# A change to a kernel

A Trainium2 kernel in Tile for eight cores. Each change is traced through the code before it is run; then its result is given, and at the end why.

## The inputs

From the reference program:

~~~python
kernel_name = 'mk_conv_seq_d2_conv_nchw512_367a32'
~~~

The reference program's inputs, by name, type and shape, before any split over the cores:

~~~text
x: bfloat16 [8, 512, 32, 32]
L0_conv_gn1_scale: bfloat16 [512]
L0_conv_gn1_bias: bfloat16 [512]
L0_conv_w_qkv: bfloat16 [1536, 512]
L0_conv_b_qkv: bfloat16 [1536]
L0_conv_w_proj: bfloat16 [512, 512]
L0_conv_b_proj: bfloat16 [512]
L0_conv_gn2_scale: bfloat16 [512]
L0_conv_gn2_bias: bfloat16 [512]
L1_conv_v_qkv: bfloat16 [1536, 512]
L1_conv_g_qkv: bfloat16 [1536]
L1_conv_v_out: bfloat16 [512, 512]
L1_conv_g_out: bfloat16 [512]
~~~

## The kernel

This version passes the check below.

~~~python
import ml_dtypes
import numpy as np
from concourse import mybir
from concourse.libnrt import (
    PhysicalAddress,
    get_dma_mask_from_physical,
    logical_to_physical_core_id,
)
import concourse.bass as bass
BF = mybir.dt.bfloat16
F32 = mybir.dt.float32
ACTF = mybir.ActivationFunctionType
ALU = mybir.AluOpType
AX = mybir.AxisListType
ENG = mybir.EngineType
GROUPS8 = [list(range(8))]
RT2 = 2.0 ** -0.5
ALL = ("core_a", "core_b", "hbm")
QB = 2
def input_shard_spec():
    return {
        "x": (ALL, None, None, None),
        "L0_conv_w_proj": (ALL, None),
        "L1_conv_v_out": (ALL, None),
        "L1_conv_g_out": (ALL,),
    }
def kernel(tc, ins, outs):
    nc = tc.nc
    te, ve, se, ge, sy = nc.tensor, nc.vector, nc.scalar, nc.gpsimd, nc.sync
    out = outs[0]
    se.preload_act_table_set("natural_log_exp_and_others")
    ident_d = nc.inline_tensor(np.eye(128, dtype=ml_dtypes.bfloat16), "ident_c")
    bd = np.kron(np.eye(8), np.full((16, 16), 1.0 / 16.0)).astype(np.float32)
    bd_d = nc.inline_tensor(bd, "bdiag_c")
    from contextlib import ExitStack
    st = ExitStack()
    cp = st.enter_context(tc.sbuf_pool(name="persist", bufs=1))
    ps = st.enter_context(tc.psum_pool(name="psum", bufs=1))
    def ps_s(shape=(128, 2, 512), dt=F32, name="pss"):
        return ps.tile(list(shape), dt, name=name, tag="S", bufs=3)
    def ps_mm(shape=(128, 512), dt=F32, name="psmm"):
        return ps.tile(list(shape), dt, name=name, tag="mm", bufs=2)
    xb = cp.tile([128, 4, 1024], BF, name="xb")
    xv = ins["x"][:, :, :, :].rearrange("b (m p) h w -> p (b m) (h w)", p=128)
    wn = cp.tile([128, 4, 3, 512], BF, name="wn", tag="P", bufs=4)
    wv = ins["L0_conv_w_qkv"][:, :].rearrange(
        "(p two s j) c -> two p j s c", two=2, s=3, j=64
    )
    prow = cp.tile([20, 128], BF, name="prow")
    prow2 = cp.tile([25, 128], BF, name="prow2")
    ge.memset(prow2[:], 0.0)
    def rows(eng, t, name, off, n):
        eng.dma_start(out=t[off : off + n, :], in_=ins[name][:].rearrange("(m p) -> m p", p=128))
    def load_wn(eng, p):
        for two in range(2):
            eng.dma_start(out=wn[two * 64 : two * 64 + 64, p], in_=wv[two, p])
    ident = cp.tile([128, 128], BF, name="ident")
    sy.dma_start(out=xb[:, 0], in_=xv[:, 0])
    se.dma_start(out=ident[:], in_=ident_d[:, :])
    sy.dma_start(out=xb[:, 1], in_=xv[:, 1])
    rows(se, prow, "L0_conv_gn1_scale", 0, 4)
    sy.dma_start(out=xb[:, 2], in_=xv[:, 2])
    rows(se, prow, "L0_conv_gn1_bias", 4, 4)
    sy.dma_start(out=xb[:, 3], in_=xv[:, 3])
    bqv = ins["L0_conv_b_qkv"][:].rearrange("(p two s j) -> two p s j", two=2, s=3, j=64)
    for two in range(2):
        se.dma_start(out=prow[8:20, two * 64 : two * 64 + 64], in_=bqv[two])
    bdiag = cp.tile([128, 128], F32, name="bdiag")
    ge.dma_start(out=bdiag[:], in_=bd_d[:, :])
    load_wn(sy, 0)
    rows(ge, prow2, "L0_conv_b_proj", 0, 4)
    rows(ge, prow2, "L0_conv_gn2_scale", 4, 4)
    rows(ge, prow2, "L0_conv_gn2_bias", 8, 4)
    rows(ge, prow2, "L1_conv_g_qkv", 12, 12)
    ge.dma_start(out=prow2[24:25, 0:64], in_=ins["L1_conv_g_out"][:].rearrange("(a p) -> a p", a=1))
    for p in range(1, 4):
        load_wn(sy, p)
    vq = cp.tile([128, 12, 512], BF, name="vq", tag="vq")
    vqd = ins["L1_conv_v_qkv"][:, :].rearrange("(t p) c -> p t c", p=128)
    for q in range(3):
        sy.dma_start(out=vq[:, 4 * q : 4 * q + 4], in_=vqd[:, 4 * q : 4 * q + 4])
    vo = cp.tile([64, 512], BF, name="vo")
    sy.dma_start(out=vo[:], in_=ins["L1_conv_v_out"][:, :])
    wp = cp.tile([64, 512], BF, name="wp")
    sy.dma_start(out=wp[:], in_=ins["L0_conv_w_proj"][:, :])
    vsl = cp.tile([128, 12, 64], BF, name="vsl")
    pid = sy.partition_id()
    with nc.allow_non_contiguous_dma("column share"):
        sy.dma_start(out=vsl[:], in_=vqd[:, :, bass.ds(pid * 64, 64)])
    eps = cp.tile([128, 1], F32, name="eps")
    ge.memset(eps[:], 1e-5)
    tiny = cp.tile([128, 1], F32, name="tiny")
    ge.memset(tiny[:], 1e-30)
    ones = cp.tile([128, 128], BF, name="ones")
    ge.memset(ones[:], 1.0)
    man = st.enter_context(tc.manual_schedule(engines={ENG.PE}))
    wT = cp.tile([128, 2, 4, 4, 128], BF, name="wT", tag="wT")
    wvT = cp.tile([128, 4, 512], BF, name="wvT", tag="wvT")
    def tr_q(p, s, eng=None):
        pt = ps_mm((128, 4, 128), BF, "ptw")
        for k in range(4):
            te.transpose(pt[:, k], wn[:, p, s, k * 128 : k * 128 + 128], ident[:])
        dst = wT[:, s, p] if s < 2 else wvT[:, :, p * 128 : p * 128 + 128]
        if eng == "act":
            se.copy(dst, pt[:])
        else:
            ve.tensor_copy(dst, pt[:])
    wz = cp.tile([128, 512], BF, name="wz", tag="own")
    ve.memset(wz[:], 0.0)
    def warm(n):
        pw = ps_mm(name="pwarm")
        for _ in range(n):
            te.matmul(pw[:], wz[:, 0:128], wz[:], start=True, stop=True)
    warm(12)
    tr_q(0, 1, "act")
    tr_q(0, 0, "act")
    prm = cp.tile([128, 20], F32, name="prm")
    ptp = ps_mm((128, 20), BF, "ptprm")
    te.transpose(ptp[:], prow[:], ident[0:20, 0:20])
    ve.tensor_copy(prm[:], ptp[:])
    prm2 = cp.tile([128, 25], F32, name="prm2")
    def tr_prm2():
        ptp = ps_mm((128, 25), BF, "ptprm")
        te.transpose(ptp[:], prow2[:], ident[0:25, 0:25])
        ve.tensor_copy(prm2[:], ptp[:])
    def bq(p, s):
        return prm[:, 8 + 3 * p + s : 9 + 3 * p + s]
    def gn_affine(sts, gamma, beta, tag, shift=None):
        n = len(sts)
        pg = ps_mm((128, 4, 2), F32, "pg")
        for i, s_ in enumerate(sts):
            te.matmul(
                pg[:].rearrange("p m s -> p (m s)"),
                bdiag[:],
                s_[:].rearrange("p m s -> p (m s)"),
                start=(i == 0),
                stop=(i == n - 1),
            )
        gm = cp.tile([128, 4, 2], F32, name="gm" + tag)
        ve.tensor_scalar(gm[:], pg[:], 1.0 / n, None, op0=ALU.mult)
        var = cp.tile([128, 4], F32, name="var" + tag)
        ve.tensor_mul(var[:], gm[:, :, 0], gm[:, :, 0])
        ve.tensor_sub(var[:], gm[:, :, 1], var[:])
        rs = cp.tile([128, 4], F32, name="rs" + tag)
        se.activation(rs[:], var[:], ACTF.Ln, bias=eps[:])
        se.activation(rs[:], rs[:], ACTF.Exp, scale=-0.5)
        if shift is not None:
            ve.tensor_sub(gm[:, :, 0], gm[:, :, 0], shift)
        a = cp.tile([128, 4], F32, name="ga" + tag)
        ve.tensor_mul(a[:], rs[:], gamma)
        b = cp.tile([128, 4], F32, name="gb" + tag)
        ve.tensor_mul(b[:], gm[:, :, 0], a[:])
        ve.tensor_sub(b[:], beta, b[:])
        return a, b
    def bn_finish(bst_m, st2_m, shift=None):
        mv = cp.tile([128, 2], F32, name="mv", tag="mv", bufs=4)
        ve.bn_aggr(mv[:], bst_m)
        if shift is None:
            ve.tensor_copy(st2_m[:, 0:1], mv[:, 0:1])
        else:
            ve.tensor_add(st2_m[:, 0:1], mv[:, 0:1], shift)
        ve.scalar_tensor_tensor(
            st2_m[:, 1:2], st2_m[:, 0:1], st2_m[:, 0:1], mv[:, 1:2], op0=ALU.mult, op1=ALU.add
        )
    st2 = cp.tile([128, 4, 2], F32, name="st2a")
    bst = cp.tile([128, 4, 2, 6], F32, name="bsta")
    junk = cp.tile([128, 1024], BF, name="junk", tag="aT")
    se.activation(junk[:], xb[:, 1], ACTF.Copy, scale=1.0 / 1024, accum_out=st2[:, 1, 0:1])
    se.activation(junk[:], xb[:, 1], ACTF.Square, scale=1.0 / 32, accum_out=st2[:, 1, 1:2])
    for m in (0, 2, 3):
        for h in range(2):
            ve.bn_stats(bst[:, m, h], xb[:, m, h * 512 : h * 512 + 512])
        bn_finish(bst[:, m].rearrange("p a b -> p (a b)"), st2[:, m])
    warm(4)
    a1, b1 = gn_affine([st2], prm[:, 0:4], prm[:, 4:8], "1")
    warm(2)
    hn = cp.tile([128, 4, 1024], BF, name="hn", tag="hn")
    for h in range(2):
        for m in (3, 0, 1, 2):
            hs = slice(h * 512, h * 512 + 512)
            if m == 3:
                se.activation(hn[:, m, hs], xb[:, m, hs], ACTF.Identity, bias=b1[:, m : m + 1], scale=a1[:, m : m + 1])
            else:
                ve.tensor_scalar(
                    hn[:, m, hs], xb[:, m, hs], a1[:, m : m + 1], b1[:, m : m + 1], op0=ALU.mult, op1=ALU.add
                )
    qk = cp.tile([128, 2, 4, 1024], BF, name="qk", tag="qk")
    V = cp.tile([128, 8, 8, 65], BF, name="V")
    ge.memset(V[:, :, :, 64:65], 1.0)
    aT = cp.tile([128, 8, 512], BF, name="aT", tag="aT")
    ac = cp.tile([128, 4, 1024], BF, name="ac", tag="ac")
    zall = cp.tile([128, 2, 8, 4], F32, name="zall")
    def proj_qk(s, p, h):
        pm = ps_mm()
        for k in (0, 1, 2, 3):
            te.matmul(
                pm[:], wT[:, s, p, k], hn[:, k, h * 512 : h * 512 + 512],
                start=(k == 0), stop=(k == 3),
            )
        ve.tensor_scalar(
            qk[:, s, p, h * 512 : h * 512 + 512], pm[:], bq(p, s), None, op0=ALU.add
        )
    def proj_v(stile):
        pm = ps_mm()
        for k in range(4):
            te.matmul(
                pm[:], hn[:, k, stile * 128 : stile * 128 + 128], wvT[:, k],
                start=(k == 0), stop=(k == 3),
            )
        ve.tensor_copy(V[:, stile, :, 0:64], pm[:].rearrange("p (h j) -> p h j", j=64))
    Pt = {}
    def unit(half, p, s8):
        if s8 == 0:
            Pt[half, p] = cp.tile([128, 8, 2, 512], BF, name="P", tag="P", bufs=4)
        P = Pt[half, p]
        hs = slice(half * 512, half * 512 + 512)
        S = ps_s()
        for hd in range(2):
            pr = slice(hd * 64, hd * 64 + 64)
            te.matmul(
                S[:, hd], qk[pr, 1, p, s8 * 128 : s8 * 128 + 128], qk[pr, 0, p, hs],
                start=True, stop=True,
            )
        se.activation(P[:, s8], S[:], ACTF.Exp, scale=0.125)
    def attn_v(half, p, hd):
        P = Pt[half, p]
        h = 2 * p + hd
        av = ps_mm((128, 4, 65), name="av")
        for tt in range(4):
            for s8 in range(8):
                te.matmul(
                    av[:, tt], P[:, s8, hd, tt * 128 : tt * 128 + 128], V[:, s8, h],
                    start=(s8 == 0), stop=(s8 == 7),
                )
        ve.tensor_copy(zall[:, half, h], av[:, :, 64])
        rz = cp.tile([128, 4], F32, name="rz", tag="rz", bufs=4)
        ve.reciprocal(rz[:], zall[:, half, h])
        ve.tensor_mul(
            aT[:, half * 4 : half * 4 + 4, h * 64 : h * 64 + 64],
            av[:, :, 0:64],
            rz[:].unsqueeze(2).broadcast_to([128, 4, 64]),
        )
    def a_tr(half, p):
        pt = ps_mm((128, 4, 128), BF, "pta")
        for i in range(4):
            te.transpose(pt[:, i], aT[:, half * 4 + i, p * 128 : p * 128 + 128], ident[:])
        ve.tensor_scalar(
            ac[:, p, half * 512 : half * 512 + 512], pt[:].rearrange("p a b -> p (a b)"),
            bq(p, 2), None, op0=ALU.add,
        )
    every = cp.tile([128, 4, 4, 512], BF, name="every")
    def wcol(kind, k, m):
        return every[:, kind, k, m * 128 : m * 128 + 128]
    o1 = cp.tile([128, 4, 512], BF, name="o1")
    bst2 = cp.tile([128, 4, 2, 6], F32, name="bstb")
    st2h = [cp.tile([128, 4, 2], F32, name=f"st2b{h}") for h in range(2)]
    def proj_mm(pm, half, m, ks):
        for k in ks:
            te.matmul(
                pm, wcol(3, k, m), ac[:, k, half * 512 : half * 512 + 512],
                start=(k == 0), stop=(k == 3),
            )
    def proj_h0(m):
        pm = ps_mm()
        proj_mm(pm[:], 0, m, range(4))
        ve.bn_stats(bst2[:, m, 0], pm[:])
        ve.tensor_copy(o1[:, m], pm[:])
        bn_finish(bst2[:, m, 0], st2h[0][:, m], prm2[:, m : m + 1])
    own = cp.tile([128, 4, 4, 64], BF, name="own", tag="own")
    rw = cp.tile([128, 13], F32, name="rw")
    rw2 = cp.tile([128, 12], F32, name="rw2")
    rqk = cp.tile([128, 4], F32, name="rqk")
    vsg = cp.tile([128, 12, 64], BF, name="vsg")
    bstw = cp.tile([128, 13, 6], F32, name="bstw")
    mvw = cp.tile([128, 13, 2], F32, name="mvw")
    ge.memset(mvw[:], 1.0)
    def fold_st(t):
        if t < 12:
            ve.bn_stats(bstw[:, t], vq[:, t])
            ve.bn_aggr(mvw[:, t], bstw[:, t])
        else:
            ve.bn_stats(bstw[0:64, 12], vo[:])
            ve.bn_aggr(mvw[0:64, 12], bstw[0:64, 12])
    def fold_prep():
        ss = cp.tile([128, 13], F32, name="ssw")
        ve.tensor_mul(ss[:], mvw[:, :, 0], mvw[:, :, 0])
        ve.tensor_add(ss[:], ss[:], mvw[:, :, 1])
        se.activation(rw[:], ss[:], ACTF.Ln, scale=512.0)
        se.activation(rw[:], rw[:], ACTF.Exp, scale=-0.5)
        ve.tensor_mul(rw[:], rw[:], prm2[:, 12:25])
        ve.tensor_scalar(vo[:], vo[:], rw[0:64, 12:13], None, op0=ALU.mult)
        ve.tensor_mul(rw2[:], rw[:, 0:12], rw[:, 0:12])
        ve.tensor_mul(rqk[:], rw[:, 0:4], rw[:, 4:8])
        ve.tensor_mul(vsg[:], vsl[:], rw2[:].unsqueeze(2).broadcast_to([128, 12, 64]))
        ve.tensor_mul(vsl[:, 0:4], vsl[:, 0:4], rqk[:].unsqueeze(2).broadcast_to([128, 4, 64]))
    woT = cp.tile([128, 4, 64], BF, name="woT")
    def fold_tr():
        pt = ps_mm((128, 2, 4, 64), BF, "ptf")
        for k in range(4):
            te.transpose(pt[:, 0, k], vo[:, k * 128 : k * 128 + 128], ident[0:64, 0:64])
            te.transpose(pt[:, 1, k], wp[:, k * 128 : k * 128 + 128], ident[0:64, 0:64])
        ve.tensor_mul(woT[:], pt[:, 0], rw[:, 8:12].unsqueeze(2).broadcast_to([128, 4, 64]))
        ve.tensor_copy(own[:, 3], pt[:, 1])
    def fold_ab():
        pm = ps_mm((128, 2, 4, 64), name="pab")
        for k in range(4):
            ks = slice(k * 128, k * 128 + 128)
            for o in range(4):
                te.matmul(pm[:, 0, k], vq[:, 4 + o, ks], vsl[:, o], start=(o == 0), stop=(o == 3))
        for k in range(4):
            ks = slice(k * 128, k * 128 + 128)
            for o in range(4):
                te.matmul(pm[:, 1, k], vq[:, 8 + o, ks], woT[:, o], start=(o == 0), stop=(o == 3))
        ve.tensor_copy(own[:, 0:2], pm[:])
    def fold_g():
        pm = ps_mm((128, 4, 64), name="pgg")
        for k in range(4):
            ks = slice(k * 128, k * 128 + 128)
            for i, o in enumerate(range(12)):
                te.matmul(pm[:, k], vq[:, o, ks], vsg[:, o], start=(i == 0), stop=(i == 11))
        ve.tensor_copy(own[:, 2], pm[:])
    def fold_gather():
        with tc.collective(replica_groups=GROUPS8, shared_outs=[every[:]], sems=1) as cc:
            (recv,) = cc.sems
            for q in range(2):
                cc.remote_dma_broadcast_einops(
                    every[:, 2 * q : 2 * q + 2].rearrange("p a k (r j) -> p (a k) r j", r=8),
                    own[:, 2 * q : 2 * q + 2].rearrange("p a k j -> p (a k) j"),
                    remote_sem=recv, repeat="R p f j -> S p f R j",
                )
            cc.wait_inc(recv, 32, acquire=[every[:]])
        for k in range(3):
            ve.tensor_scalar(
                every[:, 2, k, 128 * k + 128 :], every[:, 2, k, 128 * k + 128 :], 2.0, None, op0=ALU.mult
            )
    F = {i: [] for i in range(8)}
    def add(i, cost, fn, *a):
        F[i].append((cost, lambda: fn(*a)))
    def add_qk(i, p):
        if p > 0:
            add(i, 0.27, tr_q, p, 1, "act" if p == 1 else None)
            add(i, 0.27, tr_q, p, 0, "act" if p == 1 else None)
        add(i, 1.05, proj_qk, 1, p, 0)
        add(i, 1.05, proj_qk, 0, p, 0)
        add(i, 1.05, proj_qk, 1, p, 1)
    def add_av(i, h, p):
        add(i, 1.05, attn_v, h, p, 0)
        add(i, 1.05, attn_v, h, p, 1)
        return lambda: add(i, 0.27, a_tr, h, p)
    add(0, 1.05, proj_qk, 1, 0, 1)
    add_qk(0, 1)
    for pp in range(4):
        add(0, 0.27, tr_q, pp, 2, "act")
    add(0, 1.05, proj_v, 0)
    add(0, 0.0, tr_prm2)
    for t in range(4):
        add(0, 0.0, fold_st, t)
    add_qk(1, 2)
    for s8 in (1, 2, 3):
        add(1, 1.05, proj_v, s8)
        add(1, 0.0, fold_st, 2 * s8 + 2)
        add(1, 0.0, fold_st, 2 * s8 + 3)
    add_qk(2, 3)
    for s8 in (4, 5, 6):
        add(2, 1.05, proj_v, s8)
        add(2, 0.0, fold_st, s8 + 6)
    add(2, 0.0, fold_prep)
    add(3, 1.05, proj_v, 7)
    add(3, 1.05, proj_qk, 0, 0, 1)
    add(3, 0.5, fold_tr)
    add(3, 1.2, fold_ab)
    add(3, 1.8, fold_g)
    add(3, 0.0, fold_gather)
    f = add_av(3, 0, 0)
    f()
    f1 = add_av(4, 0, 1)
    add(4, 1.05, proj_qk, 0, 1, 1)
    f1()
    f = add_av(4, 0, 2)
    f()
    f1 = add_av(5, 0, 3)
    add(5, 1.05, proj_qk, 0, 2, 1)
    f1()
    f1 = add_av(5, 1, 0)
    f1()
    f1 = add_av(6, 1, 1)
    add(6, 1.05, proj_qk, 0, 3, 1)
    f1()
    add(6, 1.05, proj_h0, 0)
    add(6, 1.05, proj_h0, 1)
    f1 = add_av(7, 1, 2)
    add(7, 1.05, proj_h0, 2)
    f1()
    add(7, 1.05, proj_h0, 3)
    proj_qk(1, 0, 0)
    proj_qk(0, 0, 0)
    blocks = [(h, p) for h in range(2) for p in range(4)]
    seq = [(i, s8) for i in range(8) for s8 in range(8)]
    flat = []
    for i in range(8):
        tot = sum(c for c, _ in F[i])
        cum = 0.0
        for c, fn in F[i]:
            cum += c
            flat.append((8 * i + 8 * cum / tot, i, fn))
    j = 0
    for b in range(0, 64, QB):
        bl = seq[b : b + QB]
        while j < len(flat) and flat[j][1] < bl[0][0]:
            flat[j][2]()
            j += 1
        for i, s8 in bl:
            unit(*blocks[i], s8)
        while j < len(flat) and flat[j][0] <= b + QB + 0.5:
            flat[j][2]()
            j += 1
    while j < len(flat):
        flat[j][2]()
        j += 1
    pj = [ps_s() for _ in range(2)]
    for m in range(4):
        proj_mm(pj[m // 2][:, m % 2], 1, m, range(3))
    attn_v(1, 3, 0)
    attn_v(1, 3, 1)
    a_tr(1, 3)
    bp32 = cp.tile([128, 1], F32, name="bp32")
    junk = cp.tile([128, 512], BF, name="junk2")
    bp512 = cp.tile([128, 1], F32, name="bp512")
    ge.tensor_scalar(bp512[:], prm2[:, 0:1], 1.0 / 512, None, op0=ALU.mult)
    ge.tensor_scalar(bp32[:], prm2[:, 0:1], 512.0 ** -0.5, None, op0=ALU.mult)
    for mp in range(2):
        for m in (2 * mp, 2 * mp + 1):
            proj_mm(pj[mp][:, m % 2], 1, m, (3,))
        for m in (2 * mp, 2 * mp + 1):
            if m == 0:
                se.activation(
                    junk[:, 0:512], pj[0][:, 0], ACTF.Identity, scale=1.0 / 512, bias=bp512[:],
                    accum_out=st2h[1][:, 0, 0:1],
                )
                se.activation(
                    junk[:, 0:512], pj[0][:, 0], ACTF.Square, scale=512.0 ** -0.5, bias=bp32[:],
                    accum_out=st2h[1][:, 0, 1:2],
                )
            else:
                ve.bn_stats(bst2[:, m, 1], pj[mp][:, m % 2])
                bn_finish(bst2[:, m, 1], st2h[1][:, m], prm2[:, m : m + 1])
    a2, b2 = gn_affine(st2h, prm2[:, 4:8], prm2[:, 8:12], "2", shift=prm2[:, 0:4])
    x1 = cp.tile([128, 4, 1024], BF, name="x1")
    t1 = cp.tile([128, 4, 512], BF, name="t1", tag="wvT")
    for m in range(4):
        if m == 3:
            se.activation(o1[:, m], o1[:, m], ACTF.Identity, bias=b2[:, m : m + 1], scale=a2[:, m : m + 1])
        else:
            ve.tensor_scalar(o1[:, m], o1[:, m], a2[:, m : m + 1], b2[:, m : m + 1], op0=ALU.mult, op1=ALU.add)
        ve.tensor_add(x1[:, m, 0:512], o1[:, m], xb[:, m, 0:512])
    for m in range(4):
        se.activation(t1[:, m], pj[m // 2][:, m % 2], ACTF.Identity, bias=b2[:, m : m + 1], scale=a2[:, m : m + 1])
        ve.tensor_add(x1[:, m, 512:1024], t1[:, m], xb[:, m, 512:1024])
    xu = cp.tile([128, 4, 1024], BF, name="xu", tag="hn")
    rb = cp.tile([128, 1024], F32, name="rb")
    rp = cp.tile([128, 8], F32, name="rp")
    rps = cp.tile([128, 8], F32, name="rps")
    Vm = cp.tile([128, 8, 512], BF, name="Vm", tag="vq")
    wj = cp.tile([128, 4, 1024], BF, name="wj", tag="wT")
    e4 = cp.tile([128, 1], F32, name="e4")
    ge.memset(e4[:], 1e-4)
    def rms_chain(dst, src, n, tag):
        ln = cp.tile([128, n], F32, name="lnr" + tag, tag="lnr%d" % n, bufs=2)
        se.activation(ln[:], src, ACTF.Ln, scale=1.0 / 1536, bias=tiny[:])
        se.activation(ln[:], ln[:], ACTF.Exp, scale=0.5)
        if n > 8:
            se.activation(ln[:], ln[:], ACTF.Ln, bias=e4[:])
            se.activation(dst, ln[:], ACTF.Exp, scale=-1.0)
        else:
            ve.tensor_scalar(ln[:], ln[:], 1e-4, None, op0=ALU.add)
            ve.reciprocal(dst, ln[:])
    def g_mm(h, mp):
        hs = slice(h * 512, h * 512 + 512)
        pm = ps_s()
        for mm in range(2):
            m = 2 * mp + mm
            for k in range(m + 1):
                te.matmul(pm[:, mm], wcol(2, k, m), x1[:, k, hs], start=(k == 0), stop=(k == m))
        ve.tensor_mul(xu[:, 2 * mp : 2 * mp + 2, hs], pm[:], x1[:, 2 * mp : 2 * mp + 2, hs])
    def ones_mm(h):
        hs = slice(h * 512, h * 512 + 512)
        prb = ps_mm()
        for m in range(4):
            te.matmul(prb[:], ones[:], xu[:, m, hs], start=(m == 0), stop=(m == 3))
        pr = ps_mm((128, 4), F32, "prp")
        for t in range(4):
            for m in range(4):
                te.matmul(
                    pr[:, t : t + 1], xu[:, m, h * 512 + t * 128 : h * 512 + t * 128 + 128], ones[:, 0:1],
                    start=(m == 0), stop=(m == 3),
                )
        rms_chain(rb[:, hs], prb[:], 512, f"b{h}")
        rms_chain(rp[:, 4 * h : 4 * h + 4], pr[:], 4, f"p{h}")
    def v_mm(j2):
        pm = ps_s()
        for jj in range(2):
            j = 2 * j2 + jj
            for k in range(4):
                te.matmul(
                    pm[:, jj], x1[:, k, j * 128 : j * 128 + 128], every[:, 1, k],
                    start=(k == 0), stop=(k == 3),
                )
        se.activation(Vm[:, 2 * j2 : 2 * j2 + 2], pm[:], ACTF.Copy, scale=RT2)
    def w_mm(h, cp2):
        hs = slice(h * 512, h * 512 + 512)
        pm = ps_s()
        for cc_ in range(2):
            c1 = 2 * cp2 + cc_
            for k in range(4):
                te.matmul(pm[:, cc_], wcol(0, k, c1), x1[:, k, hs], start=(k == 0), stop=(k == 3))
        ve.tensor_mul(
            wj[:, 2 * cp2 : 2 * cp2 + 2, hs], pm[:], rb[:, hs].unsqueeze(1).broadcast_to([128, 2, 512])
        )
    g_mm(0, 0)
    g_mm(0, 1)
    v_mm(0)
    v_mm(1)
    g_mm(1, 0)
    ones_mm(0)
    g_mm(1, 1)
    v_mm(2)
    ones_mm(1)
    w_mm(0, 0)
    w_mm(0, 1)
    w_mm(1, 0)
    w_mm(1, 1)
    ve.tensor_scalar(rps[:], rp[:], 512.0 ** -0.5, None, op0=ALU.mult)
    y = cp.tile([128, 4, 4, 256], BF, name="y", tag="qk")
    PTs = [cp.tile([128, 8, 256], BF, name="PT", tag="PT", bufs=2) for _ in range(4)]
    Pes = {}
    def s_mm(it):
        S = ps_s((128, 1024))
        for h in range(2):
            for k in range(4):
                te.matmul(
                    S[:, h * 512 : h * 512 + 512], x1[:, k, it * 128 : it * 128 + 128],
                    wj[:, k, h * 512 : h * 512 + 512], start=(k == 0), stop=(k == 3),
                )
        mx = cp.tile([128, 1], F32, name="mx", tag="mx", bufs=4)
        ve.reduce_max(mx[:], S[:], axis=AX.X)
        nm = cp.tile([128, 1], F32, name="nm", tag="nm", bufs=4)
        ve.tensor_scalar(nm[:], mx[:], rps[:, it : it + 1], -1.0, op0=ALU.mult, op1=ALU.mult)
        Pe = cp.tile([128, 1024], BF, name="Pe", tag="Pe", bufs=3)
        zz = cp.tile([128, 1], F32, name="zz", tag="zz", bufs=4)
        se.activation(Pe[:], S[:], ACTF.Exp, bias=nm[:], scale=rps[:, it : it + 1], accum_out=zz[:])
        rz = cp.tile([128, 1], F32, name="rz1", tag="rz1", bufs=4)
        ve.reciprocal(rz[:], zz[:])
        ve.scalar_tensor_tensor(Pe[:], Pe[:], rz[:], rb[:], op0=ALU.mult, op1=ALU.mult)
        Pes[it] = Pe
    def t_mm(it):
        Pe = Pes[it]
        pt = ps_mm((128, 8, 128), BF, "ptp")
        for j in range(8):
            te.transpose(pt[:, j], Pe[:, j * 128 : j * 128 + 128], ident[:])
        col = (it % 2) * 128
        se.copy(PTs[it // 2][:, :, col : col + 128], pt[:])
    def pv(c):
        PT = PTs[c]
        for mh in range(2):
            pm = ps_mm((128, 2, 256))
            ms = slice(2 * mh, 2 * mh + 2)
            for mm in range(2):
                m = mh * 2 + mm
                for j in range(8):
                    te.matmul(pm[:, mm], Vm[:, j, m * 128 : m * 128 + 128], PT[:, j], start=(j == 0), stop=(j == 7))
                if c == 3:
                    ve.scalar_tensor_tensor(
                        y[:, c, m], x1[:, m, c * 256 : c * 256 + 256], RT2, pm[:, mm], op0=ALU.mult, op1=ALU.add
                    )
            if c < 3:
                ve.scalar_tensor_tensor(
                    y[:, c, ms], x1[:, ms, c * 256 : c * 256 + 256], RT2, pm[:], op0=ALU.mult, op1=ALU.add
                )
    v_mm(3)
    s_mm(0)
    s_mm(1)
    s_mm(2)
    t_mm(0)
    s_mm(3)
    t_mm(1)
    s_mm(4)
    pv(0)
    t_mm(2)
    s_mm(5)
    t_mm(3)
    s_mm(6)
    pv(1)
    t_mm(4)
    s_mm(7)
    t_mm(5)
    t_mm(6)
    pv(2)
    t_mm(7)
    pv(3)
    stage = [cp.tile([128, 7, 4, 256], BF, name=f"stage{c}", tag="P", bufs=4) for c in range(4)]
    ov = out[:, :, :, :].rearrange("b (m p) h w -> p b m (h w)", p=128)
    pieces = [(0, 0, 4), (1, 0, 4), (2, 0, 4)] + [(3, m, m + 1) for m in range(4)]
    with tc.collective(replica_groups=GROUPS8, shared_outs=[s[:] for s in stage], sems=len(pieces)) as cc:
        for arm in tc.SwitchCoreId([ENG.Pool, ENG.SP], n=128):
            r = arm.logical % 8
            base = arm.logical - r
            def phys(k, base=base, arm=arm):
                return logical_to_physical_core_id(base + k, arm.node_id_4, trn_type="TRN2")
            dphys = phys(0)
            pa = PhysicalAddress.from_phys(dphys, node_id=arm.node_id_4)
            if r == 0:
                cc.wait_entry_barrier(synchronizes=[s[:] for s in stage])
            for i, (c, m0, m1) in enumerate(pieces):
                cs = slice(c * 256, c * 256 + 256)
                if r:
                    cc.remote_dma(
                        stage[c][:, r - 1, m0:m1], y[:, c, m0:m1], remote_sem=cc.sems[i], pid=pa.pnc,
                        routing_id=pa.rid,
                        dma_engine_mask=get_dma_mask_from_physical(arm.pa.phys, dphys),
                    )
                else:
                    tot = sum(bin(get_dma_mask_from_physical(phys(s), dphys)).count("1") for s in range(1, 8))
                    sy.dma_start(out=ov[:, 0, m0:m1, cs], in_=y[:, c, m0:m1])
                    cc.wait_inc(cc.sems[i], tot, acquire=[stage[c][:, :, m0:m1]])
                    sy.dma_start(out=ov[:, 1:8, m0:m1, cs], in_=stage[c][:, :, m0:m1])
    st.close()
~~~

## The check

Each version is built for the chip and then run in the instruction-level simulator with its race detector on. The run must end, and the outputs must be finite and agree with the reference within bounds. A version can fail by a data race, a semaphore race, a deadlock, NaN or inf, wrong values, a read of memory that it has not written, or a refusal by the build. The simulator fills memory that was never written with NaN and refuses most reads of bytes that still belong to an earlier tile. Tile gives a tile its slot at its first write; tiles of one tag take their slots in the order in which the code first writes them, while other ready work may be reordered; a deadlock over slots is found when the kernel is built.

## Change 1, to the kernel above

~~~diff
--- before.py
+++ after.py
@@ -105,19 +105,25 @@
             se.copy(dst, pt[:])
         else:
             ve.tensor_copy(dst, pt[:])
-    wz = cp.tile([128, 512], BF, name="wz", tag="own")
+    wz = cp.tile([128, 512], BF, name="wz")
     ve.memset(wz[:], 0.0)
     def warm(n):
         pw = ps_mm(name="pwarm")
         for _ in range(n):
             te.matmul(pw[:], wz[:, 0:128], wz[:], start=True, stop=True)
     warm(12)
-    tr_q(0, 1, "act")
-    tr_q(0, 0, "act")
+    def tr_pre(p):
+        pt = ps_s((128, 4, 4, 128), BF, "ptpre")
+        for s in (1, 0, 2):
+            for k in range(4):
+                te.transpose(pt[:, s, k], wn[:, p, s, k * 128 : k * 128 + 128], ident[:])
+        se.copy(wT[:, 0:2, p], pt[:, 0:2])
+        ve.tensor_copy(wvT[:, :, p * 128 : p * 128 + 128], pt[:, 2])
     prm = cp.tile([128, 20], F32, name="prm")
     ptp = ps_mm((128, 20), BF, "ptprm")
     te.transpose(ptp[:], prow[:], ident[0:20, 0:20])
     ve.tensor_copy(prm[:], ptp[:])
+    tr_pre(0)
     prm2 = cp.tile([128, 25], F32, name="prm2")
     def tr_prm2():
         ptp = ps_mm((128, 25), BF, "ptprm")
@@ -136,20 +142,20 @@
                 start=(i == 0),
                 stop=(i == n - 1),
             )
-        gm = cp.tile([128, 4, 2], F32, name="gm" + tag)
-        ve.tensor_scalar(gm[:], pg[:], 1.0 / n, None, op0=ALU.mult)
         var = cp.tile([128, 4], F32, name="var" + tag)
-        ve.tensor_mul(var[:], gm[:, :, 0], gm[:, :, 0])
-        ve.tensor_sub(var[:], gm[:, :, 1], var[:])
+        mu = cp.tile([128, 4], F32, name="mu" + tag)
+        ve.tensor_scalar(mu[:], pg[:, :, 0], 1.0 / n, None, op0=ALU.mult)
+        ve.tensor_mul(var[:], mu[:], mu[:])
+        ve.scalar_tensor_tensor(var[:], pg[:, :, 1], 1.0 / n, var[:], op0=ALU.mult, op1=ALU.subtract)
         rs = cp.tile([128, 4], F32, name="rs" + tag)
         se.activation(rs[:], var[:], ACTF.Ln, bias=eps[:])
         se.activation(rs[:], rs[:], ACTF.Exp, scale=-0.5)
         if shift is not None:
-            ve.tensor_sub(gm[:, :, 0], gm[:, :, 0], shift)
+            ve.tensor_sub(mu[:], mu[:], shift)
         a = cp.tile([128, 4], F32, name="ga" + tag)
         ve.tensor_mul(a[:], rs[:], gamma)
         b = cp.tile([128, 4], F32, name="gb" + tag)
-        ve.tensor_mul(b[:], gm[:, :, 0], a[:])
+        ve.tensor_mul(b[:], mu[:], a[:])
         ve.tensor_sub(b[:], beta, b[:])
         return a, b
     def bn_finish(bst_m, st2_m, shift=None):
@@ -171,9 +177,9 @@
         for h in range(2):
             ve.bn_stats(bst[:, m, h], xb[:, m, h * 512 : h * 512 + 512])
         bn_finish(bst[:, m].rearrange("p a b -> p (a b)"), st2[:, m])
-    warm(4)
     a1, b1 = gn_affine([st2], prm[:, 0:4], prm[:, 4:8], "1")
-    warm(2)
+    warm(3)
+    tr_pre(1)
     hn = cp.tile([128, 4, 1024], BF, name="hn", tag="hn")
     for h in range(2):
         for m in (3, 0, 1, 2):
@@ -336,62 +342,87 @@
     F = {i: [] for i in range(8)}
     def add(i, cost, fn, *a):
         F[i].append((cost, lambda: fn(*a)))
-    def add_qk(i, p):
-        if p > 0:
-            add(i, 0.27, tr_q, p, 1, "act" if p == 1 else None)
-            add(i, 0.27, tr_q, p, 0, "act" if p == 1 else None)
-        add(i, 1.05, proj_qk, 1, p, 0)
-        add(i, 1.05, proj_qk, 0, p, 0)
-        add(i, 1.05, proj_qk, 1, p, 1)
-    def add_av(i, h, p):
-        add(i, 1.05, attn_v, h, p, 0)
-        add(i, 1.05, attn_v, h, p, 1)
-        return lambda: add(i, 0.27, a_tr, h, p)
-    add(0, 1.05, proj_qk, 1, 0, 1)
-    add_qk(0, 1)
-    for pp in range(4):
-        add(0, 0.27, tr_q, pp, 2, "act")
-    add(0, 1.05, proj_v, 0)
+    def qk_(i, s, p, h):
+        add(i, 1.05, proj_qk, s, p, h)
+    def tr_(i, p, s):
+        add(i, 0.27, tr_q, p, s, "act" if s == 2 else None)
+    def v_(i, s8):
+        add(i, 1.05, proj_v, s8)
+    def st_(i, *ts):
+        for t in ts:
+            add(i, 0.0, fold_st, t)
+    def av_(i, h, p, hd):
+        add(i, 1.05, attn_v, h, p, hd)
+    def at_(i, h, p):
+        add(i, 0.27, a_tr, h, p)
+    def pj_(i, m):
+        add(i, 1.05, proj_h0, m)
+    qk_(0, 1, 0, 1)
+    tr_(0, 2, 2)
+    qk_(0, 1, 1, 0)
+    tr_(0, 3, 2)
+    qk_(0, 0, 1, 0)
+    tr_(0, 2, 1)
+    qk_(0, 1, 1, 1)
+    tr_(0, 2, 0)
+    v_(0, 0)
+    tr_(0, 3, 1)
+    v_(0, 1)
+    tr_(0, 3, 0)
     add(0, 0.0, tr_prm2)
-    for t in range(4):
-        add(0, 0.0, fold_st, t)
-    add_qk(1, 2)
-    for s8 in (1, 2, 3):
-        add(1, 1.05, proj_v, s8)
-        add(1, 0.0, fold_st, 2 * s8 + 2)
-        add(1, 0.0, fold_st, 2 * s8 + 3)
-    add_qk(2, 3)
-    for s8 in (4, 5, 6):
-        add(2, 1.05, proj_v, s8)
-        add(2, 0.0, fold_st, s8 + 6)
+    qk_(1, 1, 2, 0)
+    qk_(1, 0, 2, 0)
+    st_(1, 0, 1)
+    v_(1, 2)
+    qk_(1, 1, 2, 1)
+    st_(1, 2, 3)
+    v_(1, 3)
+    st_(1, 4, 5)
+    v_(1, 4)
+    qk_(2, 1, 3, 0)
+    st_(2, 6, 7)
+    qk_(2, 0, 3, 0)
+    st_(2, 8, 9)
+    v_(2, 5)
+    qk_(2, 1, 3, 1)
+    st_(2, 10, 11)
+    v_(2, 6)
+    st_(2, 12)
     add(2, 0.0, fold_prep)
-    add(3, 1.05, proj_v, 7)
-    add(3, 1.05, proj_qk, 0, 0, 1)
+    v_(3, 7)
+    qk_(3, 0, 0, 1)
+    av_(3, 0, 0, 0)
+    av_(3, 0, 0, 1)
     add(3, 0.5, fold_tr)
+    at_(3, 0, 0)
     add(3, 1.2, fold_ab)
     add(3, 1.8, fold_g)
     add(3, 0.0, fold_gather)
-    f = add_av(3, 0, 0)
-    f()
-    f1 = add_av(4, 0, 1)
-    add(4, 1.05, proj_qk, 0, 1, 1)
-    f1()
-    f = add_av(4, 0, 2)
-    f()
-    f1 = add_av(5, 0, 3)
-    add(5, 1.05, proj_qk, 0, 2, 1)
-    f1()
-    f1 = add_av(5, 1, 0)
-    f1()
-    f1 = add_av(6, 1, 1)
-    add(6, 1.05, proj_qk, 0, 3, 1)
-    f1()
-    add(6, 1.05, proj_h0, 0)
-    add(6, 1.05, proj_h0, 1)
-    f1 = add_av(7, 1, 2)
-    add(7, 1.05, proj_h0, 2)
-    f1()
-    add(7, 1.05, proj_h0, 3)
+    qk_(4, 0, 1, 1)
+    av_(4, 0, 1, 0)
+    av_(4, 0, 1, 1)
+    qk_(4, 0, 2, 1)
+    at_(4, 0, 1)
+    av_(5, 0, 2, 0)
+    av_(5, 0, 2, 1)
+    qk_(5, 0, 3, 1)
+    at_(5, 0, 2)
+    av_(5, 0, 3, 0)
+    av_(5, 0, 3, 1)
+    av_(6, 1, 0, 0)
+    at_(6, 0, 3)
+    av_(6, 1, 0, 1)
+    pj_(6, 0)
+    at_(6, 1, 0)
+    av_(6, 1, 1, 0)
+    av_(6, 1, 1, 1)
+    pj_(6, 1)
+    at_(6, 1, 1)
+    av_(7, 1, 2, 0)
+    pj_(7, 2)
+    av_(7, 1, 2, 1)
+    pj_(7, 3)
+    at_(7, 1, 2)
     proj_qk(1, 0, 0)
     proj_qk(0, 0, 0)
     blocks = [(h, p) for h in range(2) for p in range(4)]
@@ -417,34 +448,41 @@
     while j < len(flat):
         flat[j][2]()
         j += 1
-    pj = [ps_s() for _ in range(2)]
-    for m in range(4):
-        proj_mm(pj[m // 2][:, m % 2], 1, m, range(3))
+    bp512 = cp.tile([128, 1], F32, name="bp512")
+    ge.tensor_scalar(bp512[:], prm2[:, 0:1], 1.0 / 512, None, op0=ALU.mult)
+    bp32 = cp.tile([128, 1], F32, name="bp32")
+    ge.tensor_scalar(bp32[:], prm2[:, 0:1], 512.0 ** -0.5, None, op0=ALU.mult)
+    pj = []
+    for m in range(2):
+        pj.append(ps_s(name="pj")[:, 0])
+        proj_mm(pj[m], 1, m, range(3))
     attn_v(1, 3, 0)
     attn_v(1, 3, 1)
+    pj.append(ps_s(name="pj")[:, 0])
+    proj_mm(pj[2], 1, 2, range(3))
     a_tr(1, 3)
-    bp32 = cp.tile([128, 1], F32, name="bp32")
-    junk = cp.tile([128, 512], BF, name="junk2")
-    bp512 = cp.tile([128, 1], F32, name="bp512")
-    ge.tensor_scalar(bp512[:], prm2[:, 0:1], 1.0 / 512, None, op0=ALU.mult)
-    ge.tensor_scalar(bp32[:], prm2[:, 0:1], 512.0 ** -0.5, None, op0=ALU.mult)
-    for mp in range(2):
-        for m in (2 * mp, 2 * mp + 1):
-            proj_mm(pj[mp][:, m % 2], 1, m, (3,))
-        for m in (2 * mp, 2 * mp + 1):
-            if m == 0:
-                se.activation(
-                    junk[:, 0:512], pj[0][:, 0], ACTF.Identity, scale=1.0 / 512, bias=bp512[:],
-                    accum_out=st2h[1][:, 0, 0:1],
-                )
-                se.activation(
-                    junk[:, 0:512], pj[0][:, 0], ACTF.Square, scale=512.0 ** -0.5, bias=bp32[:],
-                    accum_out=st2h[1][:, 0, 1:2],
-                )
-            else:
-                ve.bn_stats(bst2[:, m, 1], pj[mp][:, m % 2])
-                bn_finish(bst2[:, m, 1], st2h[1][:, m], prm2[:, m : m + 1])
+    pj.append(ps_mm(name="pj3")[:])
+    proj_mm(pj[3], 1, 3, range(3))
+    for m in range(4):
+        proj_mm(pj[m], 1, m, (3,))
+    warm(5)
+    jk = cp.tile([128, 512], BF, name="junk2")
+    se.activation(
+        jk[:], pj[0], ACTF.Identity, scale=1.0 / 512, bias=bp512[:], accum_out=st2h[1][:, 0, 0:1]
+    )
+    se.activation(
+        jk[:], pj[0], ACTF.Square, scale=512.0 ** -0.5, bias=bp32[:], accum_out=st2h[1][:, 0, 1:2]
+    )
+    mv3 = cp.tile([128, 3, 2], F32, name="mv3")
+    for m in range(1, 4):
+        ve.bn_stats(bst2[:, m, 1], pj[m])
+        ve.bn_aggr(mv3[:, m - 1], bst2[:, m, 1])
+    ve.tensor_add(st2h[1][:, 1:4, 0], mv3[:, :, 0], prm2[:, 1:4])
+    sq3 = cp.tile([128, 3], F32, name="sq3")
+    ve.tensor_mul(sq3[:], st2h[1][:, 1:4, 0], st2h[1][:, 1:4, 0])
+    ve.tensor_add(st2h[1][:, 1:4, 1], sq3[:], mv3[:, :, 1])
     a2, b2 = gn_affine(st2h, prm2[:, 4:8], prm2[:, 8:12], "2", shift=prm2[:, 0:4])
+    warm(4)
     x1 = cp.tile([128, 4, 1024], BF, name="x1")
     t1 = cp.tile([128, 4, 512], BF, name="t1", tag="wvT")
     for m in range(4):
@@ -454,7 +492,7 @@
             ve.tensor_scalar(o1[:, m], o1[:, m], a2[:, m : m + 1], b2[:, m : m + 1], op0=ALU.mult, op1=ALU.add)
         ve.tensor_add(x1[:, m, 0:512], o1[:, m], xb[:, m, 0:512])
     for m in range(4):
-        se.activation(t1[:, m], pj[m // 2][:, m % 2], ACTF.Identity, bias=b2[:, m : m + 1], scale=a2[:, m : m + 1])
+        se.activation(t1[:, m], pj[m], ACTF.Identity, bias=b2[:, m : m + 1], scale=a2[:, m : m + 1])
         ve.tensor_add(x1[:, m, 512:1024], t1[:, m], xb[:, m, 512:1024])
     xu = cp.tile([128, 4, 1024], BF, name="xu", tag="hn")
     rb = cp.tile([128, 1024], F32, name="rb")
@@ -533,6 +571,7 @@
     y = cp.tile([128, 4, 4, 256], BF, name="y", tag="qk")
     PTs = [cp.tile([128, 8, 256], BF, name="PT", tag="PT", bufs=2) for _ in range(4)]
     Pes = {}
+    PeA = cp.tile([128, 4, 1024], BF, name="PeA", tag="ac")
     def s_mm(it):
         S = ps_s((128, 1024))
         for h in range(2):
@@ -545,12 +584,12 @@
         ve.reduce_max(mx[:], S[:], axis=AX.X)
         nm = cp.tile([128, 1], F32, name="nm", tag="nm", bufs=4)
         ve.tensor_scalar(nm[:], mx[:], rps[:, it : it + 1], -1.0, op0=ALU.mult, op1=ALU.mult)
-        Pe = cp.tile([128, 1024], BF, name="Pe", tag="Pe", bufs=3)
+        Pe = PeA[:, it % 4]
         zz = cp.tile([128, 1], F32, name="zz", tag="zz", bufs=4)
-        se.activation(Pe[:], S[:], ACTF.Exp, bias=nm[:], scale=rps[:, it : it + 1], accum_out=zz[:])
+        se.activation(Pe, S[:], ACTF.Exp, bias=nm[:], scale=rps[:, it : it + 1], accum_out=zz[:])
         rz = cp.tile([128, 1], F32, name="rz1", tag="rz1", bufs=4)
         ve.reciprocal(rz[:], zz[:])
-        ve.scalar_tensor_tensor(Pe[:], Pe[:], rz[:], rb[:], op0=ALU.mult, op1=ALU.mult)
+        ve.scalar_tensor_tensor(Pe, Pe, rz[:], rb[:], op0=ALU.mult, op1=ALU.mult)
         Pes[it] = Pe
     def t_mm(it):
         Pe = Pes[it]
@@ -559,47 +598,26 @@
             te.transpose(pt[:, j], Pe[:, j * 128 : j * 128 + 128], ident[:])
         col = (it % 2) * 128
         se.copy(PTs[it // 2][:, :, col : col + 128], pt[:])
-    def pv(c):
-        PT = PTs[c]
-        for mh in range(2):
-            pm = ps_mm((128, 2, 256))
-            ms = slice(2 * mh, 2 * mh + 2)
-            for mm in range(2):
-                m = mh * 2 + mm
-                for j in range(8):
-                    te.matmul(pm[:, mm], Vm[:, j, m * 128 : m * 128 + 128], PT[:, j], start=(j == 0), stop=(j == 7))
-                if c == 3:
-                    ve.scalar_tensor_tensor(
-                        y[:, c, m], x1[:, m, c * 256 : c * 256 + 256], RT2, pm[:, mm], op0=ALU.mult, op1=ALU.add
-                    )
-            if c < 3:
-                ve.scalar_tensor_tensor(
-                    y[:, c, ms], x1[:, ms, c * 256 : c * 256 + 256], RT2, pm[:], op0=ALU.mult, op1=ALU.add
-                )
+    def pv(c, m):
+        pm = ps_mm((128, 256))
+        for j in range(8):
+            te.matmul(pm[:], Vm[:, j, m * 128 : m * 128 + 128], PTs[c][:, j], start=(j == 0), stop=(j == 7))
+        ve.scalar_tensor_tensor(
+            y[:, c, m], x1[:, m, c * 256 : c * 256 + 256], RT2, pm[:], op0=ALU.mult, op1=ALU.add
+        )
     v_mm(3)
-    s_mm(0)
-    s_mm(1)
-    s_mm(2)
-    t_mm(0)
-    s_mm(3)
-    t_mm(1)
-    s_mm(4)
-    pv(0)
-    t_mm(2)
-    s_mm(5)
-    t_mm(3)
-    s_mm(6)
-    pv(1)
-    t_mm(4)
-    s_mm(7)
-    t_mm(5)
-    t_mm(6)
-    pv(2)
-    t_mm(7)
-    pv(3)
+    for step in (
+        "S0 S1 S2 T0 S3 T1 S4 00 01 T2 02 03 S5 T3 S6 10 11 T4 12 13 T5 S7 20 21 T6 22 T7 23 30 31 32 33"
+    ).split():
+        if step[0] == "S":
+            s_mm(int(step[1]))
+        elif step[0] == "T":
+            t_mm(int(step[1]))
+        else:
+            pv(int(step[0]), int(step[1]))
     stage = [cp.tile([128, 7, 4, 256], BF, name=f"stage{c}", tag="P", bufs=4) for c in range(4)]
     ov = out[:, :, :, :].rearrange("b (m p) h w -> p b m (h w)", p=128)
-    pieces = [(0, 0, 4), (1, 0, 4), (2, 0, 4)] + [(3, m, m + 1) for m in range(4)]
+    pieces = [(0, 0, 4), (1, 0, 4), (2, 0, 2), (2, 2, 4)] + [(3, m, m + 1) for m in range(4)]
     with tc.collective(replica_groups=GROUPS8, shared_outs=[s[:] for s in stage], sems=len(pieces)) as cc:
         for arm in tc.SwitchCoreId([ENG.Pool, ENG.SP], n=128):
             r = arm.logical % 8
@@ -622,5 +640,6 @@
                     tot = sum(bin(get_dma_mask_from_physical(phys(s), dphys)).count("1") for s in range(1, 8))
                     sy.dma_start(out=ov[:, 0, m0:m1, cs], in_=y[:, c, m0:m1])
                     cc.wait_inc(cc.sems[i], tot, acquire=[stage[c][:, :, m0:m1]])
-                    sy.dma_start(out=ov[:, 1:8, m0:m1, cs], in_=stage[c][:, :, m0:m1])
+                    for a, b in [(m0, m1)] if m1 - m0 != 2 else [(m0, m0 + 1), (m0 + 1, m1)]:
+                        sy.dma_start(out=ov[:, 1:8, a:b, cs], in_=stage[c][:, :, a:b])
     st.close()
~~~

### Trace

1. The hunks in order.
 - `wz` leaves tag "own" and gets its own 1 KiB slot.
 - `tr_pre(p)` replaces the first `tr_q` calls. It uses an S-tag PSUM tile of (128,4,4,128) BF, and writes `wT` and `wvT`.
 - `gn_affine` drops `gm` for `mu`, and reads `pg` twice.
 - The warm calls move, and `tr_pre(1)` is added.
 - The F schedule is rewritten with new helpers.
 - `pj` becomes three S tiles (bank 0 of each) plus one mm tile. Statistics for m=1..3 are batched through `mv3` and `sq3`; `warm(5)` and `warm(4)` are added.
 - `Pe` becomes `PeA[:, it % 4]` in tag "ac".
 - `pv` works per (c, m), driven by a step string.
 - `pieces` grows from 7 to 8, and two-block output DMAs are split.

2. Space. `wz` adds 1024 B. The three `Pe` buffers of 2048 B each go away. `PeA` is 4*1024*2 = 8192 B, equal to `ac`, so its tag does not grow. The new statistics tiles are tens of bytes. SBUF use falls.

3. Does `tr_pre` fit its banks? 4*4*128*2 = 4096 B, equal to `ps_s` at 2*512*4. Rows s=0,1 fill bytes 0..2047 (bank 0) and s=2 starts bank 1. ACT copies `pt[:, 0:2]` to `wT[:, 0:2, p]`, both [128,2,4,128]. VectorE copies `pt[:, 2]` ([128,4,128]) into a `wvT` slice of the same shape, from the other bank. Row s=3 is never written and never read. The transposes have unit step and even length, and accumulate nothing. PSUM is 3*2 + 2*1 = 8 banks, as before.

4. Does every weight block get transposed before use? `tr_pre(0)` and `tr_pre(1)` cover p=0,1 for s=0,1,2. F[0] holds (2,2), (3,2), (2,1), (2,0), (3,1), (3,0). The first `v_(0, 0)` comes after both s=2 calls, so all 512 columns of `wvT` exist. The first p=2 projections are in F[1] and the first p=3 ones in F[2]. `tr_pre(0)` now follows the `prow` transpose on PE, which only adds a wait on a DMA.

5. `gn_affine`: `scalar_tensor_tensor(var, pg[:, :, 1], 1.0 / n, var, mult, subtract)` gives `pg[:, :, 1]`/n − mu². One tensor input is in PSUM and the other in SBUF, which is legal for VectorE. `mu` takes the shift only after `var` has been formed, matching the old order.

6. The F schedule by hand. F[0] totals 4*1.05 + 6*0.27 + 2*1.05 = 7.92. Its first item lands at 8*1.05/7.92 = 1.06, so K(0, half 1) is issued after units s8=0,1; unit s8=4 needs it first. Block 1 needs p=1, all in F[0], and the flush `flat[j][1] < bl[0][0]` forces that. Blocks 2 and 3 get p=2 from F[1] and p=3 from F[2]. For half 1, Q(0) is in F[3], Q(1) and Q(2) in F[4], Q(3) in F[5], wanted at blocks 4, 5, 6, 7. V tiles are 0,1 / 2,3,4 / 5,6 / 7, with `v_(3, 7)` before `av_(3, 0, 0, 0)`. `fold_st` covers 0..12 before `fold_prep`, and `tr_prm2` is in F[0].

7. Could tag P deadlock, since the `av_` calls moved? `wn`, P00, P01, P02 hold four slots. P03 (block 3) takes `wn`'s, whose last read is in F[0]. P10 (block 4) needs P00's reads, in F[3]. P11 needs P01, in F[4]. P12 (block 6) needs P02 and P13 (block 7) needs P03; both are read in F[5]. Each release is traced before the block that needs it.

8. `proj_h0` reads `ac` half 0 for all four p: `at_(6, 0, 3)` precedes `pj_(6, 0)`. `fold_gather` ends F[3], so `every` is filled earlier. Every (half, p) up to (1,2) has two `av_` and one `at_`; (1,3) follows the loop.

9. The tail's PSUM slots look tight. Do the held `pj` tiles stall PE for ever? `pj[0..2]` hold all three S slots and `pj3` one mm slot. The mm order is av, av, pta, pj3, pwarm, pg, pwarm. The second av must drain for pj3, pta for pwarm, pwarm has no reader, and the last pwarm waits for VectorE to read `pg`. `g_mm(0, 0)` needs an S slot, freed by the ACT read `se.activation(t1[:, 0], pj[0], ...)`, which depends on `a2` and `b2` but on no later PE work. `ones_mm` opens two mm tiles; pj3's slot is freed by the m=3 `t1` read, again independent of later PE work. The chain therefore advances.

10. Are the split accumulation groups safe? Each `pj[m]` starts at k=0 and resumes at k=3 with other matmuls between. By the Trainium skill's PSUM page, a first matmul clears bits over its own 2 KiB bank; the four groups sit in four different banks and nothing else starts in them while they are open.

11. Statistics: m=0 comes from ACT with `bp512` and `bp32`, now written earlier by GpSimd from SBUF `prm2`. For m=1..3, `mv3[:, m - 1]` is [128,2]. Mean plus bias goes to column 0, and its square plus variance to column 1: the old formula, all slices [128,3]. All eight entries of `st2h[1]` are written before the `pg` matmul.

12. `PeA` replaces `ac`, whose last reads are the k=3 matmuls. S4 overwrites slot 0 after T0, S5 slot 1 after T1, S6 slot 2 after T2, S7 slot 3 after T3, all in step order, so Tile sees each write-after-read. `Pe` is now an access pattern, sliced again in `t_mm` just as `vqd` is.

13. The step string holds S0..S7, T0..T7 and all 16 pairs. Chunk 0 follows T1, chunk 1 T3, chunk 2 T5, chunk 3 T7. PT has two buffers: T4 opens PT2 after "03", and T6 opens PT3 after "13". `v_mm(3)` precedes them all.

14. Output: eight pieces and eight semaphores via `sems=len(pieces)`, each piece waiting on its own `tot`. Pieces (2,0,2) and (2,2,4) partition the old one. The split DMAs at (m0, m0+1) and (m0+1, m1) follow the acquire of the whole range. `a, b` shadow nothing still in use.

15. Weighing: no step produced a fault. The riskiest new access is the tail holding three S slots and one mm slot; the `t1` activations reading `pj[m]` release them without later PE work. Builder limits on the extra semaphore are not visible, but 8 is small against the 256 on the core, of which some are reserved. The forecast is a pass.

Verdict before the run: it passes the check (chance of passing: 88 in 100).

### Result

The version passed the check.

## Why change 1 passed

A near version deadlocked:

~~~text
concourse.bass_interp.DeadlockException: Deadlock detected!
Tile own_265 (needed by I-684, InstTensorCopy from kernel.py::309) is waiting for a slot of tag 'own' (without tag= or offset=, a tile's tag is its name) of pool 'persist' (bufs=1); all of that tag's slots are held by wz_153.
Tile pgg_733 (needed by I-734, InstMatmult from kernel.py::326) is waiting for a slot of tag 'mm' of pool 'psum' (bufs=2); all of that tag's slots are held by pab_691, ptf_674.
If the tiles on a line above must be live at the same time, raise bufs= for their tag or give some of them another tag.
[cut]
~~~

From that version to this one:

~~~diff
--- before.py
+++ after.py
@@ -106,5 +106,5 @@
         else:
             ve.tensor_copy(dst, pt[:])
-    wz = cp.tile([128, 512], BF, name="wz", tag="own")
+    wz = cp.tile([128, 512], BF, name="wz")
     ve.memset(wz[:], 0.0)
     def warm(n):
~~~

The easiest place to break was `wz = cp.tile([128, 512], BF, name="wz")`. The change adds `warm(5)` and `warm(4)` in the tail, and `warm` reads `wz`. So `wz` now stays live past `fold_tr`, which first writes `own`. With its own name as tag, `wz` occupies a separate slot and `own` can start.

The near version kept `tag="own"`. Its message says `own_265` waits for a slot of tag 'own' (bufs=1) held by `wz_153`. The waiting InstTensorCopy I-684 is `ve.tensor_copy(own[:, 3], pt[:, 1])`: the message puts it at line 309 and the `pgg` matmul at line 326, and in the code that copy stands 17 lines above the `te.matmul` of `fold_g`. Until it runs, `ptf_674` keeps an mm slot. `pab_691` keeps the other, because its copy also goes to `own`. So `pgg_733` gets none. PE is under `tc.manual_schedule(engines={ENG.PE})`, and the tail matmuls that would release `wz` are written after the `pgg` ones, so the circle closes.

The rule, from the message and the code: a slot passes on only after its holder's last reader, and with bufs=1 no reader may depend on the next tile of that tag. The kernel before the change could share the tag, because its last call, `warm(2)`, was written before `fold_tr`. Tile found the near fault while building, so no program reached a chip.

The trace in hindsight. The outcome was right, but the deciding line was not examined. Step 1 records that `wz` "leaves tag "own"", and step 2 only counts its bytes. Step 9 takes up the added warm calls for PSUM slots alone, and does not ask how long `wz` lives beside `own`. Step 15 therefore names the tail's PSUM slots as the riskiest place.

The slot accounting in steps 7 and 9 recounts correctly, and the result settles that the build finds no slot cycle there. The pass also settles step 15's doubt about the extra semaphore as far as the build and simulator go. The near version shows the risk that was missed.

To carry over. When a change adds later readers of a tile, list the other tiles of its tag and check that, with bufs=1, its last read is written before the next tile's first write and does not depend on it, or that it has a slot of its own.
